# A change to a kernel

A Trainium2 kernel in raw Bass. Each change is traced through the code before it is run; then its result is given, and at the end why.

## The inputs

From the reference program:

~~~python
kernel_name = 'mk_xattn_ffn_d1_seqx_r8_f1d4cc'
~~~

The reference program's inputs, by name, type and shape:

~~~text
x: float32 [16, 64, 512]
ctx_4096: float32 [16, 64, 512]
fside_Bx32xSxS2_0: float32 [16, 32, 64, 64]
mask_BxSxS2_bk0: bool [16, 64, 64]
L0_xattn_Wq: float32 [512, 4096]
L0_xattn_Wk: float32 [512, 4096]
L0_xattn_Wv: float32 [512, 4096]
L0_xattn_Wo: float32 [4096, 512]
L0_ffn_base_W: float32 [512, 512]
L0_ffn_base_b: float32 [512]
L0_ffn_router_W: float32 [15, 512]
L0_ffn_router_b: float32 [15]
L0_ffn_A: float32 [8, 16, 512]
L0_ffn_B: float32 [8, 512, 16]
L0_ffn_expert_map: int32 [15]
~~~

## The kernel

This version passes the check below. Parts that the changes do not touch are left out, as marked.

~~~python
from contextlib import ExitStack
import concourse.bass as bass
from concourse import mybir
F32 = mybir.dt.float32
F32R = mybir.dt.float32r
U32 = mybir.dt.uint32
U8 = mybir.dt.uint8
I32 = mybir.dt.int32
ALU = mybir.AluOpType
ACT = mybir.ActivationFunctionType
AX = mybir.AxisListType
P = 128
B, S, D, H, DH = 16, 64, 512, 32, 128
T = B * S
NT = T // P
DC = D // P
# ... lines 17 to 36 left out
QB = QA + 1
# ... lines 38 to 65 left out
def xattn_ffn(nc, x, ctx_in, bias_in, mask_in, Wq, Wk, Wv, Wo, base_W, base_b, router_W, router_b,
# ... lines 67 to 69 left out
    out_d = out.rearrange("(a c) s d -> (c s) a d", c=2)
# ... lines 71 to 81 left out
    x_hbm = nc.dram_tensor("x_hbm", (NT, P, D), F32).ap()
    w_hbm = nc.dram_tensor("w_hbm", (NFW, P, D), F32).ap()
    p_hbm = nc.dram_tensor("p_hbm", (H, P, NB * S), F32).ap()
    with ExitStack() as stack:
# ... lines 86 to 95 left out
        wo = [[at(f"wo_{part}{i}", R0 + 32768 + 8192 * i + 4096 * n, [P, 2, D], F32R)
# ... lines 97 to 99 left out
        a_raw = at("a_raw", R0 + 18432, [P, D])
        r_raw = at("r_raw", R0 + 20480, [32, D])
        a_back, r_back, b_back = w_stage[1], w_stage[2], w_stage[0]
        bw_raw = at("bw_raw", R0 + 24576, [P, DC, D])
        r0 = R0 + 49152
        bb = at("bb", r0, [P, D])
# ... lines 106 to 129 left out
        fw = [at("fw_hi_", R1 + 32768, [P, DC, D], F32R), at("fw_lo_", R1 + 40960, [P, DC, D], F32R)]
# ... lines 131 to 134 left out
        bt = [at("bt_hi", R2 + 8192, [P, D], F32R), at("bt_lo", R2 + 10240, [P, D], F32R)]
        R3 = 129024
        ctx = at("ctx", R3, [P, NT, D])
        y = at("y", R3, [P, NT, D])
# ... lines 139 to 154 left out
        xn = at("xn", R5 + 4096, [P, 2, D])
# ... lines 156 to 158 left out
        wo_raw = at("wo_raw", R5 + 12288, [P, 2, D])
# ... lines 160 to 163 left out
        xn2 = at("xn2", R6, [P, NX, D])
        hwT_hi = at("hwT_hi", R6 + 8192, [P, 2, P], F32R)
        hwT_lo = at("hwT_lo", R6 + 8192 + 1024, [P, 2, P], F32R)
# ... lines 167 to 190 left out
        pF = [pY[0], pY[1], pP[0], pP[1]]
# ... lines 192 to 223 left out
        stored = sem("stored")
# ... lines 225 to 253 left out
        yb_made, f_full, out_made = sem("yb_made"), sem("f_full"), sem("out_made")
        block = stack.enter_context(nc.Block())
        def ffn_weight(n, part):
# ... lines 257 to 263 left out
            else:
                dst, src = bt[part][:, :].rearrange("p (c m) -> p c m", c=DC), b_back[:, :, :]
# ... lines 266 to 270 left out
        def raw_block(w, r, c):
            raw, width = raw_of(w)
            return raw[:, 2 * r:2 * r + 2, c * width:(c + 1) * width]
# ... lines 274 to 324 left out
        def _(sp):
# ... lines 326 to 428 left out
                    store(n - 1, 2, c21_made)
                if 17 <= n < 29 and n % 3 == 2:
                    x_back((n - 17) // 3)
                if n != Q0:
                    store(n, 3, c22_made)
                if n in (0, 4, 8):
                    load_wv(n // 4 + 1)
                if n == 6:
                    for t in range(NT):
                        sp.wait_ge(turned, 8)
                        sp.dma_start(y[:, t, :], x_d[:, t, :]).then_inc(ld_x[t], 16)
                if n == 7:
                    for f in range(2):
                        for i in range(2):
                            sp.dma_start(mask8[64 * f:64 * f + 64, i::2, :], mask_d[f, i]).then_inc(ld_mask, 16)
                if n in (9, 10):
                    sp.wait_ge(prod, DONE[0, 7])
                    load_wk(n - 5)
                if n == 20:
                    load_wo(0)
                if n in (28, 29):
                    sp.wait_ge(as_lo, 8)
                    load_bias(n - 28)
            load_wk(QA - 10)
            store(QA, 0, c11_made)
            sp.wait_ge(s_full, 2)
            load_k(1)
            for h in (2, 3):
                sp.wait_ge(s_read, h - 1)
                load_bias(h)
            store(QA, 3, c22_made)
            store(QA, 1, c12_made)
            sp.wait_ge(prod, DONE[QA, 4])
            load_v(0)
            store(QA, 2, c21_made)
            load_wk(QA - 9)
            sp.wait_ge(wo_l, 1)
            load_wo(1)
            for i in range(NP - 1):
                if i + 2 < NP:
                    sp.wait_ge(s_full, 2 * i + 4)
                    load_k(i + 2)
                    for s in range(2):
                        sp.wait_ge(s_read, 2 * i + 3 + s)
                        load_bias(2 * i + 4 + s)
                if i + 24 < NSET:
                    load_wk(i + 24)
                sp.wait_ge(o_full, 4 * (i + 1))
                if i == 0:
                    for n in range(4):
                        sp.wait_ge(put[0][n], 16 * (QA // 2 + 1))
                load_v(i + 1)
                h = 2 * i + 2
                if by_blocks(h):
                    store_p(h)
                    store_p(h + 1)
                    load_p(h)
                    load_p(h + 1)
                if i + 2 < NP:
                    sp.wait_ge(wo_l, i + 2)
                    load_wo(i + 2)
                if i == 1:
                    sp.dma_start(bw_raw[:, :, :], bw_d).then_inc(ld_ffn, 16)
                    sp.dma_start(rb[:, :], router_b.partition_broadcast(P)).then_inc(ld_small, 16)
                    sp.dma_start(mapi[:, :], emap.partition_broadcast(P)).then_inc(ld_small, 16)
                if 4 <= i < 8:
                    load_w(i - 4)
                if 3 <= i < 7:
                    store_w(i - 3)
                if 5 <= i < 9:
                    load_b(i - 5)
                if i == 7:
                    sp.dma_start(a_raw[:, :], a_d).then_inc(ld_a, 16)
                    sp.wait_ge(r_clear, 1)
                    sp.dma_start(r_raw[0:NR, :], router_W).then_inc(ld_a, 16)
                if 9 <= i < 12:
                    load_w(i - 5)
                if 8 <= i < 11:
                    store_w(i - 4)
                if i == 12:
# ... lines 509 to 517 stand in the diff
            pool.wait_ge(made0, 1)
            nc.gpsimd.affine_select(out=ident[:, :], in_=ident[:, :], compare_op=ALU.not_equal, fill=1.0,
                                    base=0, pattern=[[-1, P]], channel_multiplier=1).then_inc(made, 1)
            nc.gpsimd.memset(mhalf[:, :], -0.5).then_inc(made0, 1)
            pool.wait_ge(made0, 2)
            def rstd_of(n):
                pool.wait_ge(ve_made, n + 1)
                b = n % NX
                nc.gpsimd.tensor_tensor(rstd[:, b:b + 1], ve[:, b:b + 1], mhalf[:, :], ALU.pow).then_inc(rstd_made, 1)
            def sums_of_b(w):
                tw = tw_of(w)
                wait_raw(pool, w)
                if w == 4:
                    for slot in TW:
                        pool.wait_ge(w_lo[slot], 4)
                pool.wait_ge(w_lo[3], w)
                nc.gpsimd.tensor_tensor(tw[:, 0, :, :], raw_block(w, 1, 1), raw_block(w, 0, 1), ALU.subtract
                                        ).then_inc(tw_made, 1)
                pool.wait_ge(w_lo[2], w)
                pool.wait_ge(tw_made, 4 * w + 1)
                nc.gpsimd.tensor_tensor(tw[:, 1, :, :], tw[:, 0, :, :], raw_block(w, 0, 0), ALU.add
                                        ).then_inc(tw_made, 1)
                pool.wait_ge(w_lo[4], w)
                nc.gpsimd.tensor_tensor(tw[:, 2, :, :], raw_block(w, 0, 1), raw_block(w, 0, 0), ALU.subtract
                                        ).then_inc(tw_made, 1)
                pool.wait_ge(w_lo[6], w)
                pool.wait_ge(tw_made, 4 * w + 2)
                nc.gpsimd.tensor_tensor(tw[:, 3, :, :], raw_block(w, 1, 0), tw[:, 1, :, :], ALU.subtract
                                        ).then_inc(tw_made, 1)
            def add_mask(h):
                pool.wait_ge(ld_bias[h % 2], 64 * (h // 2 + 1))
                b = bias[h % 2]
                nc.gpsimd.tensor_tensor(b[:, :, :], b[:, :, :], madd[:, :, :], ALU.add).then_inc(bias_made, 1)
            for n in range(QA + 1):
                if n in (1, 5, 9):
                    sums_of_b(n // 4 + 1)
                if n >= NV - 1:
                    sums_of_b(wset(n + 1))
                if n == Q0 - 1:
                    pool.wait_ge(mask_made, 1)
                    add_mask(0)
                    add_mask(1)
                if 15 <= n < 27 and n % 3 == 0:
                    rstd_of((n - 15) // 3 * 2)
                    rstd_of((n - 15) // 3 * 2 + 1)
            for i in range(NP):
                if i + 22 < NSET:
                    sums_of_b(i + 22)
                if i + 1 < NP:
                    add_mask(2 * i + 2)
                    add_mask(2 * i + 3)
                if i == 6:
                    pool.wait_ge(put_w, 48)
                    nc.gpsimd.memset(r_raw[:, :], 0.0).then_inc(r_clear, 1)
            pool.wait_ge(ld_small, 48)
            for t in range(NT):
                b = t % NX
                if t >= NX:
                    pool.wait_ge(xn2_made, t - NX + 1)
                rstd_of(NT + t)
                pool.wait_ge(rstd_made, NT + t + 1)
                nc.gpsimd.tensor_scalar(shift[:, b:b + 1], mv[:, b, 0:1], rstd[:, b:b + 1], -1.0, ALU.mult,
                                        ALU.mult).then_inc(shift_made, 1)
        @block.scalar
        def _(act):
            act.wait_ge(made0, 2)
            nc.scalar.activation(warm[:, :], mhalf[:, :], ACT.Exp).then_inc(warmed, 1)
            def copy_p1(n):
                act.wait_ge(prod, DONE[n, 1])
                if n >= 2:
                    act.wait_ge(c11_made, n)
                nc.scalar.copy(c1_s[:, :], x_bank(n)[:, :]).then_inc(c1_made, 1)
            def copy_u(n):
                act.wait_ge(prod, DONE[n, 6])
                if n >= 2:
                    act.wait_ge(c21_made, n - 1)
                nc.scalar.copy(u_s[n % 2][:, :], x_bank(n)[:, :]).then_inc(u_made, 1)
            def copy_v(n):
                act.wait_ge(prod, DONE[n, 5])
                if n >= 1:
# ... lines 598 to 736 left out
            w2 = next_set(QB)
# ... lines 738 to 755 left out
            higher(w2, 0)
            copy_u(QB)
            exp(1, 1)
            higher(w2, 1)
            higher(w2, 2)
            copy_v(QB)
            higher(w2, 3)
            higher(w2, 4)
# ... lines 764 to 766 left out
            higher(w2, 5)
            higher(w2, 6)
# ... lines 769 to 835 left out
            for t in range(NT):
                act.wait_ge(hwT_full, t + 1)
                nc.scalar.copy(hwT_hi[:, t % 2, :], pTurn[t % 2][:, 0:P]).then_inc(hwT_h, 1)
        @block.vector
        def _(dve):
            def lower(dst, src, hi, done):
                nc.vector.tensor_tensor(dst, src, hi.bitcast(F32), ALU.subtract).then_inc(done, 1)
            def lower_w(w, slot):
                dve.wait_ge(w_hi[slot], w + 1)
                lower(w_part(w, 1)[:, slot, :, :], w_source(w, slot), w_part(w, 0)[:, slot, :, :], w_lo[slot])
            def make_c11(n):
# ... lines 847 to 849 left out
                nc.vector.tensor_tensor(piece(n, 0), y_bank(n)[:, :], c1_s[:, :], ALU.add).then_inc(c11_made, 1)
            def make_c22(n):
# ... lines 852 to 854 left out
                nc.vector.tensor_tensor(piece(n, 3), y_bank(n)[:, :], v_s[:, :], ALU.add).then_inc(c22_made, 1)
            def make_c21(n):
                dve.wait_ge(prod, DONE[n, 4])
                wait_piece(dve, n, 2)
                nc.vector.tensor_tensor(piece(n, 2), y_bank(n)[:, :], u_s[n % 2][:, :], ALU.add).then_inc(c21_made, 1)
# ... lines 860 to 867 left out
            def sums_of_a(j):
# ... lines 869 to 885 left out
                nc.vector.tensor_tensor(s1, rows_[:, 0:2], rows_[:, 2:4], ALU.add).then_inc(sum_step, 1)
# ... lines 887 to 903 left out
            def plus_eps(n):
                b = n % NX
                nc.vector.tensor_scalar(ve[:, b:b + 1], mv[:, b, 1:2], EPS, None, ALU.add
# ... lines 907 to 943 left out
            def first_t2():
                dve.wait_ge(tw_made, 1)
                nc.vector.tensor_tensor(twv[:, 1, :, :], twv[:, 0, :, :], raw_block(0, 0, 0), ALU.add
# ... lines 947 to 955 left out
            lower_w(0, 0)
            first_low(1)
            lower_w(0, 1)
# ... lines 959 to 966 left out
            lower_w(0, 5)
            sums_of_a(1)
            lower_w(0, 3)
            sums_low(1)
            lower_w(0, 2)
# ... lines 972 to 975 left out
            lower_w(0, 4)
# ... lines 977 to 979 left out
            lower_w(0, 6)
# ... lines 981 to 985 left out
            for n in range(3, QA):
# ... lines 987 to 989 left out
                if w is not None:
                    lower_w(w, 0)
                if late is not None:
                    lower_w(late, 5)
                if n >= NV:
                    make_c11(n)
                if w is not None:
                    lower_w(w, 1)
                make_c21(n - 1)
                if late is not None:
                    lower_w(late, 6)
                if j is not None:
                    sums_of_a(j)
                if w is not None:
                    lower_w(w, 2)
                    lower_w(w, 3)
# ... lines 1006 to 1012 left out
                if w is not None:
                    lower_w(w, 4)
                if n == 15:
                    dve.wait_ge(ld_mask, 64)
                    nc.vector.tensor_scalar(madd[:, :, :], mask8[:, :, :], -NEG, NEG, ALU.mult, ALU.add
# ... lines 1018 to 1036 left out
            def add_tile(pair, t):
# ... lines 1038 to 1040 left out
                nc.vector.tensor_tensor(y[:, t, :], y[:, t, :], y_bank_of(pair, t)[:, :], ALU.add).then_inc(y_added, 1)
            def biased(h):
# ... lines 1043 to 1048 left out
                nc.vector.scalar_tensor_tensor(out=pr[h % 2][:, :, :],
                                               in0=s_bank(h)[:, :].rearrange("p (b k) -> p b k", k=S),
                                               scalar=SCALE, in1=bias[h % 2][:, :, :], op0=ALU.mult,
                                               op1=ALU.add).then_inc(s_read, 1)
# ... lines 1053 to 1061 left out
                                        ALU.mult).then_inc(sm_step, 1)
            def invert_last(h):
                s = h % 2
                dve.wait_ge(exp_made, NB * (h + 1))
                nc.vector.reciprocal(rs[:, s, :], sm[:, s, :]).then_inc(sm_step, 1)
                dve.wait_ge(sm_step, 4 * last_pair + 3 + 2 * s)
                nc.vector.tensor_tensor(rs[:, s, :], rs[:, s, :], some[:, :], ALU.mult).then_inc(sm_step, 1)
            def turn_weights(m, dst, src):
                nc.vector.transpose(dst.rearrange("p g (c q) -> p c g q", c=DC),
                                    src.rearrange("p (c g q) -> p c g q", c=DC, g=4)).then_inc(wt_made, 1)
            def prepare_ffn(i):
                if 3 <= i < 7:
                    dve.wait_ge(ld_ffn, 16)
                    if i == 6:
                        dve.wait_ge(put_w, 16)
                    turn_weights(i - 3, w_stage[(i - 3) % 3][:, :, :], bw_raw[:, i - 3, :])
                elif i == 8:
                    dve.wait_ge(ld_a, 32)
                    dve.wait_ge(put_w, 64)
                    turn_weights(DC, w_stage[0][:, :, :], a_raw[:, :])
                elif i == 9:
                    dve.wait_ge(put_w, 80)
                    turn_weights(DC + 1, w_stage[0][0:32, :, :], r_raw[:, :])
                elif i == 10:
                    dve.wait_ge(put_w, 96)
                    dve.wait_ge(ld_ffn, 16 * (1 + DC))
                    turn_weights(DC + 2, w_stage[0][:, :, :], b_raw[:, :, :].rearrange("p o n -> p (o n)"))
            def weights(h):
                dve.wait_ge(sm_step, 4 * (h // 2) + 4 + (2 * (h % 2) if h // 2 == last_pair else 0))
                nc.vector.tensor_tensor(pr[h % 2][:, :, :], pr[h % 2][:, :, :],
                                        rs[:, h % 2, :].unsqueeze(2).to_broadcast([P, NB, S]),
                                        ALU.mult).then_inc(p_made, 1)
            def turn_blocks(h):
                dve.wait_ge(p_made, h + 1)
                if h >= 4:
                    dve.wait_ge(put_p[h % 2], 16 * (h // 2 - 1))
                nc.vector.transpose(pb[h % 2][:, :, :].rearrange("p a (j q) -> p j a q", q=32),
                                    pr[h % 2][:, :, :].rearrange("p (j a) (k q) -> p j (a k) q", a=2, q=32)
                                    ).then_inc(pb_made, 1)
            def o_low(h, n):
                s = h % 2
                dve.wait_ge(o_hi, 2 * h + n + 1)
                o = oT_of(h // 2)
                lower(of_parity(o[1], s, n), pO_of[s][n][:, :].rearrange("p (t q) -> p t q", q=S),
                      of_parity(o[0], s, n), o_lo)
            def lower_wo(i):
                dve.wait_ge(wo_h, i + 1)
                hi, lo = wo[i % 2]
                lower(lo[:, :, :], wo_raw[:, :, :], hi[:, :, :], wo_l)
            def lower_of(w, slot):
                if w is not None:
                    lower_w(w, slot)
            n, w, late = QA, next_set(QA), late_set(QA)
            w2 = next_set(QB)
            lower_w(w, 0)
            lower_w(late, 5)
            make_c11(n)
            lower_w(w, 1)
            make_c21(n - 1)
            lower_w(late, 6)
            lower_w(w, 2)
            lower_w(w, 3)
            biased(0)
            largest(0)
            biased(1)
            largest(1)
            make_c22(n)
            lower_w(w, 4)
            lower_w(w, 5)
            make_c21(n)
            lower_w(w, 6)
            make_c11(QB)
            lower_w(w2, 0)
            lower_w(w2, 1)
            lower_w(w2, 2)
            invert(0)
            weights(0)
            make_c22(QB)
            weights(1)
            lower_w(w2, 3)
# ... lines 1142 to 1149 stand in the diff
                h = 2 * i
                biased(h + 2)
                largest(h + 2)
                biased(h + 3)
                largest(h + 3)
                o_low(h, 0)
                if i == 0:
                    make_c11(n)
                o_low(h, 1)
                o_low(h + 1, 0)
# ... lines 1160 to 1165 stand in the diff
                    lower_of(w, 1)
                add_tile(i, 0)
                if i == 0:
                    lower_of(w, 1)
                invert(i + 1)
                add_tile(i, 1)
                weights(h + 2)
                turn_blocks(h + 2)
                if i == NP - 3:
                    make_c22(n)
                    add_tile(i, 2)
                    weights(h + 3)
                    turn_blocks(h + 3)
                    add_tile(i, 3)
                    make_c21(n)
                    add_tile(i, 4)
                    break
                add_tile(i, 2)
                weights(h + 3)
                turn_blocks(h + 3)
                add_tile(i, 3)
                lower_of(w, 2)
                make_c22(n)
                lower_of(w, 3)
# ... lines 1190 to 1201 stand in the diff
                    dve.wait_ge(msk, 2)
                    for e in range(E):
                        nc.vector.tensor_scalar(onehot[:, e, :], mapf[:, :], float(e), None, ALU.is_equal
                                                ).then_inc(sel_made, 1)
            i = NP - 2
            h = 2 * i
            biased(h + 2)
            largest(h + 2)
            biased(h + 3)
            largest(h + 3)
            lower_wo(i)
            o_low(h, 0)
            o_low(h, 1)
            add_tile(i - 1, 5)
            o_low(h + 1, 0)
            o_low(h + 1, 1)
            add_tile(i - 1, 6)
            add_tile(i - 1, 7)
            invert_last(h + 2)
            weights(h + 2)
            turn_blocks(h + 2)
            add_tile(i, 0)
            invert_last(h + 3)
            weights(h + 3)
            turn_blocks(h + 3)
            add_tile(i, 1)
            add_tile(i, 2)
            lower_wo(NP - 1)
            add_tile(i, 3)
            split_ffn(0)
            add_tile(i, 4)
            split_ffn(1)
            add_tile(i, 5)
            split_ffn(2)
            add_tile(i, 6)
            o_low(h + 2, 0)
            o_low(h + 2, 1)
            o_low(h + 3, 0)
            o_low(h + 3, 1)
            add_tile(i, 7)
            for part in range(3, NFW):
                split_ffn(part)
            dve.wait_ge(sel_made, E)
            for part in range(2):
                ins = nc.vector.memset(ar[part][:, :, ER + NR:GW].bitcast(U32), 0)
            ins.then_inc(sel_made, 1)
            def chain(ins, n):
                ins.then_inc(r_step, 1)
                dve.wait_ge(r_step, n + 1)
            def two(bank_):
                return bank_[:, :].rearrange("p (t n) -> p t n", t=2)
            def keep(k):
                n = k * RB
                tiles = slice(k * NRB, (k + 1) * NRB)
                dve.wait_ge(g_full, (k + 1) * NRB)
                for i in (2 * k, 2 * k + 1):
                    ins = nc.vector.tensor_tensor(lg[:, 2 * i:2 * i + 2, :], two(pG[i])[:, :, ER:ER + NR],
                                                  rb[:, :].unsqueeze(1).to_broadcast([P, 2, NR]), ALU.add)
                    chain(ins, n + i - 2 * k)
                chain(nc.vector.tensor_reduce(lmax[:, tiles], lg[:, tiles, :], AX.X, ALU.max), n + 2)
                nc.vector.tensor_tensor(lg[:, tiles, :], lg[:, tiles, :],
                                        lmax[:, tiles].unsqueeze(2).to_broadcast([P, NRB, NR]), ALU.subtract
                                        ).then_inc(lg_made, 1)
                dve.wait_ge(ex_made, k + 1)
                chain(nc.vector.tensor_reduce(esum[:, tiles], ex[:, tiles, :], AX.X, ALU.add), n + 3)
                for t in range(k * NRB, (k + 1) * NRB):
                    ins = nc.vector.max(top[:, t, :], ex[:, t, :])
                chain(ins, n + 4)
                nc.vector.reciprocal(rsum[:, tiles], esum[:, tiles]).then_inc(r_step, 1)
                for t in range(k * NRB, (k + 1) * NRB):
                    ins = nc.vector.match_replace(left[:, t, :], top[:, t, :], ex[:, t, :], -1.0)
                chain(ins, n + 6)
                chain(nc.vector.scalar_tensor_tensor(out=kept[:, tiles, :], in0=left[:, tiles, :], scalar=0.0,
                                                     in1=ex[:, tiles, :], op0=ALU.is_lt, op1=ALU.mult), n + 7)
            def weigh(k):
                n = k * RB
                tiles = slice(k * NRB, (k + 1) * NRB)
                chain(nc.vector.tensor_tensor(ew[:, :, :, :], onehot[:, :, :].unsqueeze(1).to_broadcast([P, NRB, E, NR]),
                                              kept[:, tiles, :].unsqueeze(2).to_broadcast([P, NRB, E, NR]),
                                              ALU.mult), n + 8)
                chain(nc.vector.tensor_reduce(we[:, tiles, :], ew[:, :, :, :], AX.X, ALU.add), n + 9)
                chain(nc.vector.tensor_tensor(wn[:, tiles, :], we[:, tiles, :],
                                              rsum[:, tiles].unsqueeze(2).to_broadcast([P, NRB, E]), ALU.mult), n + 10)
                for t in range(k * NRB, (k + 1) * NRB):
                    nc.vector.tensor_tensor(hw[:, t, :].rearrange("p (e r) -> p e r", e=E),
                                            two(pG[t // 2])[:, t % 2, 0:ER].rearrange("p (e r) -> p e r", e=E),
                                            wn[:, t, :].unsqueeze(2).to_broadcast([P, E, R]), ALU.mult
                                            ).then_inc(hw_made, 1)
            add_tile(last_pair, 0)
            for i in range(NT + 3):
                if i < NT:
                    dve.wait_ge(y_added, last_pair * NT + i + 1)
                    sums(NT + i, i)
                    if i + 1 < NT and i > 0:
                        add_tile(last_pair, i + 1)
                    if i >= NX:
                        dve.wait_ge(shift_made, i - NX + 1)
                    moments(NT + i)
                    add_eps(NT + i)
                    if i == 0:
                        add_tile(last_pair, 1)
                if i >= 3:
                    t = i - 3
                    dve.wait_ge(turned_hi, t + 1)
                    cols = slice(t * P, (t + 1) * P)
                    lower(xT_lo[:, :, cols], pTurn[t % 2][:, :].rearrange("p (c t) -> p c t", c=DC),
                          xT_hi[:, :, cols], turned_lo)
            def lower_hw(t):
                dve.wait_ge(hwT_h, t + 1)
                lower(hwT_lo[:, t % 2, :], pTurn[t % 2][:, 0:P], hwT_hi[:, t % 2, :], hwT_l)
            def plus_bb(t):
                nc.vector.tensor_tensor(y[:, t, :], y[:, t, :], bb[:, :], ALU.add).then_inc(yb_made, 1)
            keep(0)
            weigh(0)
            keep(1)
            lower_hw(0)
            lower_hw(1)
            weigh(1)
            dve.wait_ge(xn2_made, NT)
            plus_bb(0)
# ... lines 1322 to 1330 stand in the diff
        def _(pe):
            def product(bank_, pairs, first=True, last=True, read_between=False):
                terms = [(a[i], b[j]) for a, b in pairs for i, j in ((0, 0), (1, 0), (0, 1))]
                for n, (a, b) in enumerate(terms):
                    mm = nc.tensor.matmul(bank_, a, b, start=first and n == 0, stop=last and n == len(terms) - 1,
                                          skip_group_check=read_between)
                return mm
            def of_slots(j, slot, w):
                cols, hi, lo = tile_cols(j), w_part(w, 0), w_part(w, 1)
                return [((co_hi[:, slot, c, cols], co_lo[:, slot, c, cols]), (hi[:, slot, c, :], lo[:, slot, c, :]))
                        for c in range(2)]
            def times(n, p):
                w, slot = wset(n), SLOT[p]
                pe.wait_ge(w_lo[slot], w + 1)
                if n < 4 or n in (7, Q0):
                    j = 7 if n == Q0 else n % 7
                    if 2 <= slot <= 5:
                        pe.wait_ge(as_lo, SUM_ORDER.index(j) + 1)
                    else:
                        pe.wait_ge(a6_lo if slot == 6 else a01_lo, j + 1)
                if p in (1, 2):
                    before = n - 1 if n > QB + 1 else n - 2
                    if n == QB:
                        pe.wait_ge(s_read, p)
                    elif n == 2:
                        pe.wait_ge(c12_made if p == 1 else c22_made, 1)
                    elif before >= 0:
                        pe.wait_ge(c12_made if p == 1 else c21_made, before + 1)
                else:
                    pe.wait_ge({6: c1_made, 7: c11_made, 5: u_made, 3: v_made, 4: c22_made}[p],
                               n + 1 if p in (7, 4) else n)
                hi, lo = w_part(w, 0), w_part(w, 1)
                if n < NV:
                    pairs = of_slots(tokens_of(n), slot, w)
                else:
                    ah, al = (xo_hi, xo_lo) if is_q(n) else (co_hi, co_lo)
                    pairs = [((hi[:, slot, c, :], lo[:, slot, c, :]), (ah[:, slot, c, :], al[:, slot, c, :]))
                             for c in range(2)]
                dst = (x_bank if p in (1, 6, 5, 3) else y_bank)(n)
                product(dst[:, :], pairs, first=p in (1, 2, 7), last=p in (2, 3, 4), read_between=True).then_inc(prod, 1)
            def turn(src, dst):
                for c in range(DC):
                    mm = nc.tensor.transpose(dst[:, c * P:(c + 1) * P], src[:, c * P:(c + 1) * P], ident[:, :])
                mm.then_inc(turned, 1)
            def turn_ctx(t, dst):
                pe.wait_ge(ld_ctx[t], 16)
                turn(ctx[:, t, :], dst)
            def turn_pair(j):
                if j == 2:
                    pe.wait_ge(kept0_made, 2)
                else:
                    pe.wait_ge(a6_lo, j - 1)
                turn_ctx(j, first_turn(j))
                turn_ctx(j + 4, second_turn(j))
            def warm_up(count, n=P, bank_=pY[1]):
                for _ in range(count):
                    nc.tensor.transpose(bank_[0:n, 0:n], ident[0:n, 0:n], ident[0:n, 0:n])
            pe.wait_ge(made, 1)
            cols0 = tile_cols(0)
            a21_b12 = [((a21[0][:, c, :], a21[1][:, c, :]), (b12[0][:, c, :], b12[1][:, c, :])) for c in range(2)]
            a11_b12 = [((co_hi[:, 0, c, cols0], co_lo[:, 0, c, cols0]), (b12[0][:, c, :], b12[1][:, c, :]))
                       for c in range(2)]
            a21_b11 = [((a21[0][:, c, :], a21[1][:, c, :]), (wv_hi[:, 0, c, :], wv_lo[:, 0, c, :])) for c in range(2)]
            a22_b21 = [((co_hi[:, 6, c, cols0], co_lo[:, 6, c, cols0]), (wv_hi[:, 1, c, :], wv_lo[:, 1, c, :]))
                       for c in range(2)]
            a12_b22 = [((co_hi[:, 1, c, cols0], co_lo[:, 1, c, cols0]), (wv_hi[:, 5, c, :], wv_lo[:, 5, c, :]))
                       for c in range(2)]
            a22_b22 = [((co_hi[:, 6, c, cols0], co_lo[:, 6, c, cols0]), (wv_hi[:, 5, c, :], wv_lo[:, 5, c, :]))
                       for c in range(2)]
            warm_up(8)
            turn_ctx(0, first_turn(0))
            warm_up(12)
            warm_up(26, 32)
            turn_ctx(1, first_turn(1))
            pe.wait_ge(w_lo[0], 1)
            pe.wait_ge(a01_lo, 1)
            product(pP[0][:, :], of_slots(0, 0, 0), last=False)
            times(1, 1)
            turn_ctx(4, second_turn(0))
            pe.wait_ge(w_lo[1], 1)
            product(pP[0][:, :], of_slots(0, 1, 0), first=False).then_inc(prod, 1)
# ... lines 1412 to 1414 left out
            product(pP[1][:, :], a21_b11, last=False)
            pe.wait_ge(a6_lo, 1)
            product(pP[1][:, :], a22_b21, first=False).then_inc(prod, 1)
            pe.wait_ge(c11_made, 1)
            pe.wait_ge(b12_l, 1)
            product(pP[0][:, :], a11_b12, last=False)
            pe.wait_ge(w_lo[5], 1)
            product(pP[0][:, :], a12_b22, first=False).then_inc(prod, 1)
            pe.wait_ge(c21_made, 1)
            product(pP[1][:, :], a21_b12, last=False)
            product(pP[1][:, :], a22_b22, first=False).then_inc(prod, 1)
# ... lines 1426 to 1462 left out
                    if blk == NB // 2:
                        pe.wait_ge(c22_made if s else c21_made, n + 1)
                    for half in range(2):
                        b = 4 * (blk // 2) + 2 * half + blk % 2
                        mm = nc.tensor.matmul(s_bank(h)[64 * half:64 * half + 64, blk * S:(blk + 1) * S],
                                              q[:, s, b * S:(b + 1) * S], k[:, s, b * S:(b + 1) * S],
                                              start=True, stop=True)
                mm.then_inc(s_full, 1)
            def turn_p(h):
                pe.wait_ge(p_made, h + 1)
                for j in range(NB // 2):
                    mm = nc.tensor.transpose(pT_of[h % 2][:, j * P:(j + 1) * P],
                                             pr[h % 2][:, 2 * j:2 * j + 2, :].rearrange("p a k -> p (a k)"), ident[:, :])
                mm.then_inc(t_full, 1)
            def times_v(h):
                s = h % 2
                if s == 0:
                    pe.wait_ge(ld_v, 16 * (h // 2 + 1))
                if by_blocks(h):
                    pe.wait_ge(o_lo, 4 * (h // 2))
                    pe.wait_ge(ld_p[s], 64 * (h // 2))
                else:
                    pe.wait_ge(t_made, h + 1)
                for t in range(NT):
                    for d in range(2):
                        for i in range(2):
                            rows = slice(64 * i, 64 * i + 64)
                            o = pO_of[s][i][64 * d:64 * d + 64, t * S:(t + 1) * S]
                            if by_blocks(h):
                                p = pT[s][rows, :, :].rearrange("p (f g t) (u q) -> p f g t u q", f=2, g=2, u=2)[
                                    :, t % 2, :, t // 4, t // 2 % 2, :]
                                o = o.rearrange("p (g q) -> p g q", g=2)
                            else:
                                p = pT[s][rows, t, :]
                            mm = nc.tensor.matmul(o, (v if h >= 2 else v0)[rows, t, s * DH + 64 * d:s * DH + 64 * d + 64],
                                                  p, start=True, stop=True)
                            if t == NT - 1 and d == 1:
                                mm.then_inc(o_full, 1)
            def times_wo(pair, t, heads=(0, 1)):
                if pair < last_pair:
                    if t == 0:
                        pe.wait_ge(wo_l, pair + 1)
                        pe.wait_ge(o_lo, 4 * (pair + 1))
                    if t < 2:
                        pe.wait_ge(s_read, 2 * pair + (3 + t if pair < last_pair - 1 else 4))
                    elif pair == last_pair - 1:
                        pe.wait_ge(y_added, pair * NT + t - 3)
                    elif pair < last_pair - 2 or t != 6:
                        pe.wait_ge(y_added, pair * NT + t - 1)
                dst = y_bank_of(pair, t)
                cols = slice(t * P, (t + 1) * P)
                o, w = oT_of(pair), wo[pair % 2]
                mm = product(dst[:, :], [((o[0][:, i, cols], o[1][:, i, cols]), (w[0][:, i, :], w[1][:, i, :]))
                                         for i in heads], first=heads[0] == 0, last=heads[-1] == 1)
                if heads[-1] == 1:
                    mm.then_inc(y_full, 1)
            n = QA
            times(n, 1)
            times(n - 1, 3)
            times(n, 2)
            times(n - 1, 4)
            for p in (6, 7, 5):
                times(n, p)
            scores(0)
            scores(1)
            times(n, 3)
            times(QB, 1)
            times(n, 4)
            for p in (2, 6, 7, 5):
                times(QB, p)
            times(QB + 1, 1)
            times(QB, 3)
            times(QB, 4)
            for i in range(NP - 2):
                n = QA + 2 + i
                h = 2 * i
                if i == 0:
                    turn_p(h)
                    turn_p(h + 1)
                scores(h + 2)
# ... lines 1543 to 1549 stand in the diff
                    times(n, p)
                times_wo(i, 0)
                times_wo(i, 1)
                times(n, 5)
                times_wo(i, 2)
                if i < NP - 3:
                    times_wo(i, 3)
                    times(n, 3)
                    times_wo(i, 4)
                    times_wo(i, 5)
                    times(n, 4)
                    times_wo(i, 6)
                    times_wo(i, 7)
                else:
                    times(n, 3)
                    times_wo(i, 3)
                    times(n, 4)
                    times_wo(i, 4)
            i = NP - 2
            h = 2 * i
            scores(h + 2)
            scores(h + 3)
            times_v(h)
            times_v(h + 1)
            for t in range(5, NT):
                times_wo(i - 1, t)
            for t in range(NT - 1):
                times_wo(i, t)
            times_v(h + 2)
            times_v(h + 3)
            times_wo(i, NT - 1)
            def turn_last(t):
                pe.wait_ge(xn2_made, t + 1)
                if t >= 2:
                    pe.wait_ge(turned_lo, t - 1)
                turn(xn2[:, t % NX, :], pTurn[t % 2])
            def xt_parts(t):
                cols = slice(t * P, (t + 1) * P)
                return [(xT_hi[:, c, cols], xT_lo[:, c, cols]) for c in range(DC)]
            def h_and_logits(t):
                pe.wait_ge(turned_lo, t + 1)
                if t == 0:
                    pe.wait_ge(fw_lo, NFW)
                    pe.wait_ge(sel_made, E + 1)
                product(pG[t // 2][:, t % 2 * ARW:t % 2 * ARW + GW],
                        [(xt, (ar[0][:, c, 0:GW], ar[1][:, c, 0:GW])) for c, xt in enumerate(xt_parts(t))]
                        ).then_inc(g_full, 1)
            def base(t):
                if t >= 4:
                    pe.wait_ge(out_made, t - 3)
                elif t >= 2:
                    pe.wait_ge(hw_made, NRB)
                product(pF[t % 4][:, :], [(xt, (fw[0][:, c, :], fw[1][:, c, :])) for c, xt in enumerate(xt_parts(t))],
                        last=False)
            def turn_hw(t):
                pe.wait_ge(hw_made, t + 1)
                if t >= 2:
                    pe.wait_ge(hwT_l, t - 1)
# ... lines 1608 to 1615 stand in the diff
            for t in range(4):
                times_wo(last_pair, t, heads=(0,))
            pe.wait_ge(o_lo, 2 * H)
            for t in range(4):
                times_wo(last_pair, t, heads=(1,))
            for i in range(4, NT + 7):
                if i < NT:
                    pe.wait_ge(y_added, last_pair * NT + (i - 3))
                    times_wo(last_pair, i)
                if 5 <= i < NT + 5:
                    turn_last(i - 5)
                if i >= 7:
                    h_and_logits(i - 7)
                    if i == NT + 2:
                        pe.wait_ge(y_added, (last_pair + 1) * NT)
            base(0)
            base(1)
            turn_hw(0)
            turn_hw(1)
            base(2)
            lora(0)
            for t in range(2, NT - 2):
                turn_hw(t)
                base(t + 1)
                lora(t - 1)
            turn_hw(NT - 2)
            lora(NT - 3)
            turn_hw(NT - 1)
            base(NT - 1)
            lora(NT - 2)
            lora(NT - 1)
_INS = ["x", "ctx_4096", "fside_Bx32xSxS2_0", "mask_BxSxS2_bk0", "L0_xattn_Wq", "L0_xattn_Wk", "L0_xattn_Wv",
        "L0_xattn_Wo", "L0_ffn_base_W", "L0_ffn_base_b", "L0_ffn_router_W", "L0_ffn_router_b", "L0_ffn_A",
        "L0_ffn_B", "L0_ffn_expert_map"]
def kernel(**inputs):
    import numpy as _np
    import concourse.bacc as _bacc
    from concourse import mybir as _mybir
    from concourse.bass_utils import run_bass_kernel_spmd as _run
    nc = _bacc.Bacc("TRN2", target_bir_lowering=False, num_devices=1)
    arrays, args = {}, []
    for name in _INS:
        a = _np.ascontiguousarray(inputs[name])
        arrays[f"in_{name}"] = a
        args.append(nc.dram_tensor(f"in_{name}", a.shape, _mybir.dt.from_np(a.dtype), kind="ExternalInput").ap())
    out = nc.dram_tensor("out_0", (B, S, D), _mybir.dt.float32, kind="ExternalOutput").ap()
    xattn_ffn(nc, *args, out)
    r = _run(nc, [arrays], core_ids=[0])
    return r.results[0]["out_0"]
~~~

## The check

Each version is built for the chip and then run in the instruction-level simulator with its race detector on. The run must end, and the outputs must be finite and agree with the reference within bounds. A version can fail by a data race, a semaphore race, a deadlock, NaN or inf, wrong values, a read of memory that it has not written, or a refusal by the build. The simulator fills memory that was never written with NaN and refuses most reads of bytes that still belong to an earlier tile.

## Change 1, to the kernel above

~~~diff
--- before.py
+++ after.py
@@ -509,9 +509,11 @@
                     sp.wait_ge(wt_made, NFW)
                     sp.dma_start(bb[:, :], base_b.partition_broadcast(P)).then_inc(ld_small, 16)
             for t in range(NT):
-                sp.wait_ge(out_made, t + 1)
-                sp.dma_start(out_d[:, t, :], y[:, t, :]).then_inc(stored, 16)
-            sp.wait_ge(stored, 16 * NT)
+                width = D // 2 if t == NT - 1 else D
+                for c in range(0, D, width):
+                    sp.wait_ge(out_made, t + 1 + c // width)
+                    sp.dma_start(out_d[:, t, c:c + width], y[:, t, c:c + width]).then_inc(stored, 16)
+            sp.wait_ge(stored, 16 * (NT + 1))
         @block.gpsimd
         def _(pool):
             nc.gpsimd.memset(ident[:, :], 0.0).then_inc(made0, 1)
@@ -1142,8 +1144,6 @@
             lower_w(w2, 4)
             make_c21(QB)
             lower_wo(0)
-            lower_w(w2, 5)
-            lower_w(w2, 6)
             for i in range(NP - 2):
                 n = QA + 2 + i
                 w = next_set(n)
@@ -1160,6 +1160,9 @@
                 if i:
                     make_c11(n)
                 o_low(h + 1, 1)
+                if i == 0:
+                    lower_w(w2, 5)
+                    lower_w(w2, 6)
                 lower_of(w, 0)
                 prepare_ffn(i)
                 if i:
@@ -1190,12 +1193,15 @@
                 lower_of(w, 4)
                 add_tile(i, 4)
                 lower_of(w, 5)
-                lower_wo(i + 1)
+                if i:
+                    lower_wo(i + 1)
                 add_tile(i, 5)
                 make_c21(n)
                 add_tile(i, 6)
                 lower_of(w, 6)
                 add_tile(i, 7)
+                if i == 0:
+                    lower_wo(i + 1)
                 if i == 3:
                     dve.wait_ge(ld_small, 32)
                     nc.vector.tensor_copy(mapf[:, :], mapi[:, :]).then_inc(msk, 1)
@@ -1322,9 +1328,12 @@
             for t in range(NT):
                 if t + 1 < NT:
                     plus_bb(t + 1)
-                dve.wait_ge(f_full, t + 1)
                 dve.wait_ge(yb_made, t + 1)
-                nc.vector.tensor_tensor(y[:, t, :], y[:, t, :], pF[t % 4][:, :], ALU.add).then_inc(out_made, 1)
+                width = D // 2 if t == NT - 1 else D
+                for c in range(0, D, width):
+                    dve.wait_ge(f_full, t + 1 + c // width)
+                    nc.vector.tensor_tensor(y[:, t, c:c + width], y[:, t, c:c + width], pF[t % 4][:, c:c + width],
+                                            ALU.add).then_inc(out_made, 1)
                 if t + 2 < NT:
                     lower_hw(t + 2)
         @block.tensor
@@ -1543,7 +1552,7 @@
                 scores(h + 3)
                 times_v(h)
                 products = [1, 2, 6, 7] if i else [2, 6, 7]
-                if i % 4 == 3:
+                if i % 4 == 3 or i % 4 == 0 and i:
                     times(n, products.pop(0))
                 times_v(h + 1)
                 for p in products:
@@ -1608,8 +1617,11 @@
                 nc.tensor.transpose(pTurn[t % 2][:, 0:P], hw[:, t, :], ident[:, :]).then_inc(hwT_full, 1)
             def lora(t):
                 pe.wait_ge(hwT_l, t + 1)
-                product(pF[t % 4][:, :], [((hwT_hi[:, t % 2, :], hwT_lo[:, t % 2, :]), (bt[0][:, :], bt[1][:, :]))],
-                        first=False).then_inc(f_full, 1)
+                width = D // 2 if t == NT - 1 else D
+                for c in range(0, D, width):
+                    product(pF[t % 4][:, c:c + width], [((hwT_hi[:, t % 2, :], hwT_lo[:, t % 2, :]),
+                                                         (bt[0][:, c:c + width], bt[1][:, c:c + width]))],
+                            first=False, read_between=width < D).then_inc(f_full, 1)
             pe.wait_ge(wo_l, last_pair + 1)
             pe.wait_ge(o_lo, 2 * H - 2)
             pe.wait_ge(y_added, last_pair * NT - 2)
~~~

### Trace

1. The hunks, in order.
   - SP tail: the last tile of `y` is stored in two column halves. It touches `out_made`, `stored`, `out_d`.
   - Vector prologue: `lower_w(w2, 5)` and `lower_w(w2, 6)` leave it and go into `i == 0`, after `o_low(h + 1, 1)`. They touch `w_hi`, `w_lo[5]`, `w_lo[6]`.
   - Vector loop: at `i == 0`, `lower_wo(1)` moves from before `add_tile(0, 5)` to after `add_tile(0, 7)`. It touches `wo_h`, `wo_l`, `wo[1]`, `wo_raw`.
   - Vector tail: the add for tile 7 is split at column 256. It touches `f_full`, `out_made`, `pF[3]`.
   - Tensor loop: `times(n, 1)` goes before `times_v(h + 1)` at i = 4, 8, 12 also.
   - `lora(7)`: two products, columns 0:256 and 256:512 of `pF[3]`, each incrementing `f_full`.

2. Output counts. T = 1024, NT = 8. For t = 0..6, `width` is 512, one trip, and the SP wait is `out_made` at t + 1. For t = 7, `width` is 256: c = 0 waits for 8 and c = 256 waits for 9. Vector makes 7 + 2 = 9 increments. SP issues 9 DMAs, so `stored` ends at 144, and the wait is `16 * (NT + 1)` = 144. Only this total is waited for, so a partial count cannot be mistaken for one DMA. The other reader of `out_made` is `base(t)` with `t - 3`, at most 4 for t = 7, which the extra ninth increment does not alter. The counts agree.

3. Could the store of half 0 touch bytes Vector is writing? SP reads `y[:, 7, 0:256]` while Vector writes `y[:, 7, 256:512]`. These bytes are disjoint in SBUF, and `yb_made` at 8 precedes both adds. This closes by address.

4. Moved `lower_w(w2, 5)` and `lower_w(w2, 6)`: can Tensor or Pool block before Vector reaches them? `w2 = next_set(QB)` serves n = QB + 1 = QA + 2, the n of i = 0. Before Vector reaches them it needs `biased(2)`, `biased(3)`, four `o_low` calls and `make_c11(n)`. Tensor supplies these through `scores(2)`, `scores(3)`, `times_v(0)`, `times_v(1)` and `times(n, 2)`. The order `lower_w(w, 0)`, `lower_w(late, 5)`, `lower_w(w, 1)`, `make_c21`, `lower_w(late, 6)` matches Tensor's `times(n, 1)`, `times(n - 1, 3)`, `times(n, 2)`, `times(n - 1, 4)`. Slots 5 and 6 thus appear to serve products 3 and 4, and Tensor runs those after `times_wo(0, 3)` and `times_wo(0, 5)`. Slots 0 to 4 of `w2` are lowered before the loop. The `SLOT` table is left out.

5. Pool in the same stretch: i = 0 runs `sums_of_b(22)`, whose `w_lo[6]` wait is 22, then `add_mask(2)` and `add_mask(3)`. The next set waits for `w_lo[6]` at 23, and that comes after the masks that `biased(2)` and `biased(3)` need. SP has issued `load_bias(2)` and `load_bias(3)` before its loop, so a delayed `load_wk(24)` does not starve those. No cycle follows from the printed lines; Scalar's stream here is left out.

6. Moved `lower_wo(1)`: it writes the low part of `wo[1]`, while `times_wo(0, t)` reads `wo[0]`. Vector reaches it after `add_tile(0, 7)`, which needs `y_full` from `times_wo(0, 7)`. That call waits for `y_added` and never for `wo_l` at 2. The waiter at 2 is `times_wo(1, 0)`, one iteration later, and SP's `load_wo(2)`, which stands after SP's `load_v(1)` and `load_p` calls. `wo_raw` is kept until `wo_l` reaches 2. The wait lines close this.

7. `times(n, 1)` at i = 4, 8, 12, for example n = QA + 6. The waits are `w_lo[slot]` for its set, and `c12_made` at n, since `before = n - 1`. `lower_of(w, 0)` for this set ran one iteration earlier. The product 3 that feeds c12 of n - 1 ran in the iteration before, ahead of `times_wo(i - 1, 4)`. The existing case i = 3, 7, 11 makes the same move with the same waits, but whether Scalar's order is uniform in i stands in left-out lines. `products.pop(0)` removes 1, so `[2, 6, 7]` remain and nothing is issued twice.

8. `lora(7)`, arithmetic. `base(7)` runs `product(..., last=False)` over 512 columns with start on its first matmul, so the written bits are set on all columns of `pF[3]`, which is `pP[1]`. Both halves use `first=False`, so each half accumulates onto its base. The bank is 512 fp32 = 2 KiB. The halves of `bt` are 256 columns wide. Values come out right on this account, and the operands keep their types and memories. The group check is skipped for `lora(7)`'s own matmuls through `read_between=width < D`.

9. `lora(7)`, ordering. Do Tensor's second half and Vector's first read overlap? Tensor issues three matmuls on `pF[3][:, 0:256]`, the last with `.then_inc(f_full, 1)`, giving 8. It then issues three on `pF[3][:, 256:512]` with no wait between them. Vector executes `dve.wait_ge(f_full, 8)` and reads `pF[3][:, 0:256]`. `yb_made` at 8 was met by `plus_bb(7)` one trip before, so nothing else holds Vector back. Nothing orders this read with the second half's writes; `f_full` at 9 gates only the second read.

10. Bytes differ in step 9, but the bank and all four quadrants are the same. The Trainium skill's page on PSUM says that a TensorE write and a VectorE read in one bank and quadrant at once raise `PSUM_COLLISION`, disjoint columns included, and that the guard must be by bank and quadrant. Matmuls finish in issue order, so the increment to 8 comes while the three later matmuls remain. The old code incremented `f_full` only after the last matmul on the bank, and for t = 0..6 the new code still does.

11. Do the printed lines elsewhere keep banks apart? `base(t)` takes a bank back after `out_made`, `turn_hw` waits for `hwT_l`, and `keep` waits for four `g_full` increments before reading whole `pG` banks. The split of `lora(7)` is the one printed place where a read and writes of one bank are left open to each other.

12. Weighing. The reorderings close on their printed waits, with Scalar's stream unseen. The output counts close at 9 and 144. The unordered pair on `pP[1]` at tile 7 is present on every schedule, since no wait separates `f_full` = 8 from the second half. The forecast is a data race by PSUM bank; the remaining doubt is whether the detector judges by bank or by bytes, as the bytes are disjoint.

Verdict before the run: it fails with a data race (chance of passing: 36 in 100).

### Result

The version failed with a data race.

~~~text
PsumBankConflict: PSUM bank conflict (core 0): DVE READ(pP1) and the earlier PE WRITE(pP1) both use PSUM bank 1, partitions 0-31, and nothing orders them: the earlier instruction is PE instruction #4717 and engine DVE is only synchronized with PE instructions through #4714.
Prior Instruction I-11812 :  PE Matmult out=[dt.float32@pP1_set+256:[[512, 128], [1, 256]]] in=[dt.float32r@bt_lo_96_set+256:[[512, 128], [1, 256]], dt.float32r@hwT_hi_137_set+128:[[256, 128], [1, 128]]] start_tensor_calc=False stop_tensor_calc=True tile_size=(128, 128) tile_position=(0, 0)  update:S[f_full]++1
Current Instruction I-5978 : DVE TensorTensor wait:S[f_full]>=8 out=[dt.float32@y_98_set+3584:[[4096, 128], [1, 256]]] in=[dt.float32@y_98_set+3584:[[4096, 128], [1, 256]], dt.float32@pP1_set:[[512, 128], [1, 256]]] op=AluOpType.add  update:S[out_made]++1
~~~

## Trying a fix

Steps 9 and 10 found it: f_full at 8 covers PE through #4714, while #4717 ends the second half of lora(7), still writing pP1, bank 1, as DVE reads columns 0:256. That half needs its own bank; pF[0] is free once out_made reaches 5, and the overlap stays.

~~~diff
--- before.py
+++ after.py
@@ -1333,5 +1333,6 @@
                 for c in range(0, D, width):
                     dve.wait_ge(f_full, t + 1 + c // width)
-                    nc.vector.tensor_tensor(y[:, t, c:c + width], y[:, t, c:c + width], pF[t % 4][:, c:c + width],
+                nc.vector.tensor_tensor(y[:, t, c:c + width], y[:, t, c:c + width],
+                                            pF[(t + c // width) % 4][:, c:c + width],
                                             ALU.add).then_inc(out_made, 1)
                 if t + 2 < NT:
@@ -1605,10 +1606,13 @@
                         ).then_inc(g_full, 1)
             def base(t):
-                if t >= 4:
-                    pe.wait_ge(out_made, t - 3)
-                elif t >= 2:
-                    pe.wait_ge(hw_made, NRB)
-                product(pF[t % 4][:, :], [(xt, (fw[0][:, c, :], fw[1][:, c, :])) for c, xt in enumerate(xt_parts(t))],
-                        last=False)
+                width = D // 2 if t == NT - 1 else D
+                for c in range(0, D, width):
+                    if t >= 4:
+                        pe.wait_ge(out_made, t - 3 + c // width)
+                    elif t >= 2:
+                        pe.wait_ge(hw_made, NRB)
+                    product(pF[(t + c // width) % 4][:, c:c + width],
+                            [(xt, (fw[0][:, k, c:c + width], fw[1][:, k, c:c + width]))
+                             for k, xt in enumerate(xt_parts(t))], last=False)
             def turn_hw(t):
                 pe.wait_ge(hw_made, t + 1)
@@ -1620,7 +1624,8 @@
                 width = D // 2 if t == NT - 1 else D
                 for c in range(0, D, width):
-                    product(pF[t % 4][:, c:c + width], [((hwT_hi[:, t % 2, :], hwT_lo[:, t % 2, :]),
-                                                         (bt[0][:, c:c + width], bt[1][:, c:c + width]))],
-                            first=False, read_between=width < D).then_inc(f_full, 1)
+                    product(pF[(t + c // width) % 4][:, c:c + width],
+                            [((hwT_hi[:, t % 2, :], hwT_lo[:, t % 2, :]),
+                              (bt[0][:, c:c + width], bt[1][:, c:c + width]))],
+                            first=False).then_inc(f_full, 1)
             pe.wait_ge(wo_l, last_pair + 1)
             pe.wait_ge(o_lo, 2 * H - 2)
~~~

Half 0 stays in pF[3] and half 1 takes pF[0], so the first read meets no write to its bank. The wait for out_made at 5 follows lora(4), already issued before base(7), so it adds no cycle. Each half now has a matching start and stop in its own bank, and the group check is back on. The counts 9 and 144 stand. A fault in the reordered loop, hidden by left-out lines, is the main doubt. Chance of passing: 88 in 100.

The patched version deadlocked.

~~~text
DeadlockException: Deadlock detected!
simulate(): machine quiescent with 5 timeline(s) still parked — deadlock:
  Core 0: SP is stuck at I-1201 (DMACopy, kernel.py:515): out_made (Sem233) is 8 and must be >= 9. Everything found on this core that adds to it has run; DVE I-5979 (TensorTensor, kernel.py:1335) is the last in program order.
  Core 0: PL is stuck at I-11839 (EventSemaphore, just after kernel.py:581): barrier_Pool_Activation_PE_DVE_SP_gather (Sem96) is 3 and must be >= 4. SP I-11836 (Drain, just after kernel.py:515) would add 1, but comes 2 instructions after I-1201, where SP is stuck.
  Core 0: ACT is stuck at I-11831 (EventSemaphore, just after kernel.py:840): barrier_Pool_Activation_PE_DVE_SP_release (Sem97) is 0 and must be >= 1. PL I-11840 (EventSemaphore) would add 4, but comes 1 instruction after I-11839, where PL is stuck.
[cut]
~~~

### A second try, on top of the first

The first cause stands; its patch fell short. Its replacement put `nc.vector.tensor_tensor(` level with `for c in range(0, D, width):`, so the add follows the loop instead of standing in it. For t = 0..6 the loop has one trip and nothing changes. For t = 7, DVE waits for f_full at 8 and at 9, then adds once, with c = 256. That makes 7 + 1 = 8 increments. SP is at line 515 with out_made 8 and needs 9; DVE I-5979 is the last that adds. PL and ACT wait at closing barriers behind SP; the message is cut after them. Columns 0:256 of tile 7 would also miss their add. The repair must put the add back in the loop, once per half; lowering SP's count would leave that half wrong.

~~~diff
--- before.py
+++ after.py
@@ -1333,5 +1333,5 @@
                 for c in range(0, D, width):
                     dve.wait_ge(f_full, t + 1 + c // width)
-                nc.vector.tensor_tensor(y[:, t, c:c + width], y[:, t, c:c + width],
+                    nc.vector.tensor_tensor(y[:, t, c:c + width], y[:, t, c:c + width],
                                             pF[(t + c // width) % 4][:, c:c + width],
                                             ALU.add).then_inc(out_made, 1)
~~~

With the add inside the loop, tile 7 increments out_made at 8 and at 9, and both stores go out. The first add reads pF[3] after f_full 8 while PE may write only pF[0]; the second reads pF[0] after 9. The last run got to the end of every compute stream but SP's last store, so the reordered loop holds. The remaining doubt is the first read beside the second half, which has not yet run in this form, and the values. Chance of passing: 93 in 100.

The patched version passed the check.

The run confirms that each half of tile 7 is added and stored, and that the two banks satisfy the detector; the patched version was not run on a chip. The patch cures the fault: PE's second half and DVE's first add may still overlap, now in different banks. It splits `base(7)` too, and the second part now waits for tile 4's add, `out_made` at 5, where the whole of `base(7)` waited for tile 3's, at 4. The first try's sentence that the counts 9 and 144 stand was false of its own patch, in which Vector made only 8 increments; it is true of the last one. The moved calls passed together with it.

## Why change 1 failed

The rule is in the Trainium skill's PSUM page: accesses by two engines must be ordered per bank and quadrant, not per address. Before the change, `lora` incremented `f_full` only after its last matmul on the bank, and Vector read nothing of the bank before that.

The second fault came from the first patch: a wait for a count ends only if that many increments are executed, so every trip that SP counts needs its own add.

On a chip the same pair may collide if the two accesses overlap in time. The page measured `PSUM_COLLISION`, status 1004 and mostly wrong read data for such overlapping pairs, disjoint columns included. This kernel itself was not run there.

The trace in hindsight. The forecast was right, and steps 9 and 10 decided it. The result settles the doubt in step 12 whether the detector judges by bank or by bytes: it judges by bank and partitions. The patched version keeps the moved `lower_w` and `lower_wo` calls, the earlier `times(n, 1)` and the nine `out_made` increments, so the doubts of steps 4, 5 and 7 end well in the simulator. Step 4 rested on the unprinted `SLOT` table, and steps 5 and 7 on Scalar's unprinted stream.

To carry over. When a matmul output is split into column parts so that another engine can start early, check whether the parts share a PSUM bank and quadrant; a semaphore per part does not order the first part's read against the next part's writes.
